# A change to a kernel

A Trainium2 kernel in raw Bass. Each change is traced through the code before it is run; then its result is given, and at the end why.

## The inputs

The reference program's inputs, by name, type and shape:

~~~text
x: float32 [64, 256, 256]
ctx_1024: float32 [64, 120, 256]
mask_Bx1xS2_bk0: bool [64, 1, 120]
L0_xattn_W_out: float32 [256, 256]
L0_xattn_scale: float32 []
L0_xattn_log_C: float32 []
L0_ffn_cn_w1: float32 [256, 256]
L0_ffn_cn_b1: float32 [256]
L0_ffn_cn_w2: float32 [256, 128]
L0_ffn_cn_b2: float32 [128]
L0_ffn_cn_w3: float32 [128, 64]
L0_ffn_cn_b3: float32 [64]
L0_ffn_cn_w4: float32 [64, 1]
L0_ffn_cn_b4: float32 [1]
L0_ffn_gc_w1: float32 [256, 128]
L0_ffn_gc_b1: float32 [128]
L0_ffn_gc_w2: float32 [128, 64]
L0_ffn_gc_b2: float32 [64]
L0_ffn_gc_w3: float32 [64, 1]
L0_ffn_gc_b3: float32 [1]
L0_ffn_adaptive_range: float32 [1]
~~~

## The kernel

This version passes the check below. Parts that the changes do not touch are left out, as marked.

~~~python
from contextlib import ExitStack
import concourse.bass as bass
from concourse import mybir
ALU = mybir.AluOpType
ACT = mybir.ActivationFunctionType
AX = mybir.AxisListType
F32 = mybir.dt.float32
F16 = mybir.dt.float16
U8 = mybir.dt.uint8
P = 128
EPS = 1e-5
MASKED = -1e30
EXP_ROOM = 64.0
F_SCALE = 256.0
W_SCALE = 256.0
TINY = 1e-30
CT_LEAST = 1e-18
def xattn_ffn_kernel(nc, x, ctx, mask, W_out, scale, log_C,
                     cn_w1, cn_b1, cn_w2, cn_b2, cn_w3, cn_b3, cn_w4, cn_b4,
                     gc_w1, gc_b1, gc_w2, gc_b2, gc_w3, gc_b3, adaptive_range, out):
    NB, S, E = x.shape
# ... lines 22 to 31 left out
    M2, M3 = cn_w2.shape[1], cn_w3.shape[1]
    G1, G2 = gc_w1.shape[1], gc_w2.shape[1]
# ... lines 34 to 47 left out
    with ExitStack() as stack:
        def sb(name, shape, dt=F32):
            return stack.enter_context(nc.sbuf_tensor(name, shape, dt))
        def sem(name):
            return stack.enter_context(nc.semaphore(name))
        ident = sb("ident", [P, P])
        parity = sb("parity", [P, 2])
        ones = sb("ones", [P, P])
        wo_t = sb("wo_t", [P, EK, E])
        w1_hl = sb("w1_hl", [P, 2, EK, E], F16)
        w1t_hl = sb("w1t_hl", [P, 2, EK, E], F16)
        w_max = sb("w_max", [P, 1])
        w_row = sb("w_row", [1, 1])
        w_inv = sb("w_inv", [P, 1])
        uv_scale = sb("uv_scale", [P, 1])
        w2 = sb("w2", [P, EK, M2])
        w3 = sb("w3", [P, M3])
        w4col = sb("w4col", [P, 1])
        w4rep = sb("w4rep", [P, 2, P])
        g1 = sb("g1", [P, EK, G1])
        g2 = sb("g2", [P, G2])
        g3col = sb("g3col", [P, 1])
        g3rep = sb("g3rep", [P, P])
# ... lines 71 to 75 left out
        scal = sb("scal", [P, 8])
        half_b4 = sb("half_b4", [P, 1])
        half_gb3 = sb("half_gb3", [P, 1])
        sign = sb("sign", [P, 1])
        c_tok = sb("c_tok", [P, 1])
        c_glob = sb("c_glob", [P, 1])
        neg_sign = sb("neg_sign", [P, 1])
# ... lines 83 to 122 left out
        w1, w1_twist, wo_in = move_u[:, :, 0:E], move_u[:, :, E:2 * E], move_v[:, :, 0:E]
# ... lines 124 to 158 left out
        L3_BANK = TR_BANK
        SMALL_AT = S
        TOKEN_AT = S + 32
        L4_BANK = X_BANK
        L4_PAIR = (0, 1)
        def banks(first, n=1):
            return ps_flat[:, first * BANK:(first + n) * BANK]
        s_w, s_wt = sem("s_w"), sem("s_wt")
        s_mask = sem("s_mask")
        s_scal = sem("s_scal")
        s_ldx = [sem(f"s_ldx{n}") for n in range(NLOAD)]
        s_ldc = [sem(f"s_ldc{n}") for n in range(NLOAD)]
        s_st = [sem(f"s_st{n}") for n in range(XR)]
        s_pool0, s_vec0, s_act0, s_pe0 = sem("s_pool0"), sem("s_vec0"), sem("s_act0"), sem("s_pe0")
        s_va = [sem(f"s_va{n}") for n in range(VR)]
        s_stats = sem("s_stats")
        s_mv = sem("s_mv")
        s_var, s_var2 = sem("s_var"), sem("s_var2")
        s_neg1, s_neg2 = sem("s_neg1"), sem("s_neg2")
        s_rstd = sem("s_rstd")
        s_qhat = sem("s_qhat")
        s_qtr, s_qt = sem("s_qtr"), sem("s_qt")
        s_ktr, s_kt = sem("s_ktr"), sem("s_kt")
        s_score = sem("s_score")
        s_tanh = sem("s_tanh")
        s_exp = sem("s_exp")
        s_pv = sem("s_pv")
        s_ot = sem("s_ot")
        s_inv = sem("s_inv")
        s_on = sem("s_on")
        s_oft = sem("s_oft")
        s_proj = sem("s_proj")
        s_y = sem("s_y")
        s_stats2, s_mv2, s_rstd2, s_fhat = sem("s_stats2"), sem("s_mv2"), sem("s_rstd2"), sem("s_fhat")
        s_ftr = sem("s_ftr")
        s_ft = sem("s_ft")
        s_sl1, s_vl1, s_ul1 = sem("s_sl1"), sem("s_vl1"), sem("s_ul1")
        s_u0 = sem("s_u0")
        s_fhi, s_flo = sem("s_fhi"), sem("s_flo")
        s_uv = sem("s_uv")
        s_side = sem("s_side")
        s_h1 = sem("s_h1")
# ... lines 201 to 207 stand in the diff
        s_ttok = sem("s_ttok")
        s_row = [sem(f"s_row{n}") for n in range(2)]
        s_coef = sem("s_coef")
        s_tw, s_fac = sem("s_tw"), sem("s_fac")
        s_glob, s_gact, s_gcs = sem("s_glob"), sem("s_gact"), sem("s_gcs")
        s_ratio = sem("s_ratio")
        s_res = sem("s_res")
        s_end_tw_dve, s_end_tw_pool = sem("s_end_tw_dve"), sem("s_end_tw_pool")
        s_end_x, s_end_coef = sem("s_end_x"), sem("s_end_coef")
        COEFS = 16
        HIGH_AT = (2, 4)
        PARTS_FIRST = 2
        LOW_LAST = {2: ((0, 0), (0, 1)), 4: ((1, 0),), 7: ((1, 1),)}
        SIDE_PRODUCTS = {3: (0, 0, 4), 4: (0, 4, 6), 5: (1, 0, 4), 6: (1, 4, 6), 7: (2, 0, 4)}
        SIDE_OUT = {4: 0, 6: 1}
        END_TW_DVE, END_TW_POOL = (0, 2), (1, 3, 4, 5, 6, 7)
        LAST = NGROUPS - 1
        PART = GROUP // 2
# ... lines 226 to 232 stand in the diff
        weight_loads = [
            (wo_in, W_out.rearrange("(k p) f -> p k f", p=P)),
            (w1, cn_w1.rearrange("(k p) f -> p k f", p=P)),
            (w2[:], cn_w2.rearrange("(k p) f -> p k f", p=P)),
            (w3[:], cn_w3),
            (w4col[0:M3, :], cn_w4), (w4col[M3:P, :], cn_w4),
            (g1[:], gc_w1.rearrange("(k p) f -> p k f", p=P)),
            (g2[:], gc_w2),
            (g3col[0:G2, :], gc_w3),
            (b1[:, 0:1], col(cn_b1[0:P])), (b1[:, 1:2], col(cn_b1[P:E])),
            (b2[:], col(cn_b2)),
            (b3[0:M3, :], col(cn_b3)), (b3[M3:P, :], col(cn_b3)),
            (gb1[:], col(gc_b1)),
            (gb2[0:G2, :], col(gc_b2)),
        ]
        scalar_loads = [(scal[:, n:n + 1], one.partition_broadcast(P))
                        for n, one in enumerate((scale, log_C, cn_b4, gc_b3, adaptive_range))]
        weight_loads += scalar_loads[2:]
        n_weights = 16 * (len(weight_loads) - 2)
        def slots():
            for i in range(-2, NB + LAG):
                yield "attention", i
                done = i - LAG
                if done >= 0 and (done + 1) % GROUP == 0:
                    yield "ffn", done // GROUP
        def end_source(n, t):
            return xy[:, (NB - GROUP + n) % XR, t * E:(t + 1) * E]
        def end_twisted(n, t):
            return v_t[:].rearrange("p k (b e) -> p (k b) e", e=TT * E)[:, n, t * E:(t + 1) * E]
        def end_x(n, t):
            return f_t[:].rearrange("p k (b e) -> p (k b) e", e=TT * E)[:, n, t * E:(t + 1) * E]
        def after_ffn(i):
            return i >= GROUP + LAG and (i - LAG) % GROUP == 0
        def ahead_in_slot(i):
            if i < GROUP + LAG:
                return i + 2 if i >= 0 else None
            at = (i - LAG) % GROUP
            return None if at in (0, 1, 4) else i + 3 if at < 4 else i + 2
        def ahead_in_ffn(g):
            early = g * GROUP + GROUP + LAG
            return [b for b in range(early + 2, early + 5) if b < NB]
        def groups_before(i):
# ... lines 275 to 286 left out
        def _(eng):
# ... lines 288 to 317 left out
                            eng.dma_start(tok_c[:, cyc, one:one + 1], coup[0:1, turn % 2, at:at + P]) \
                               .then_inc(s_row[turn % 2], 16)
            late = []
            for kind, i in slots():
                if kind != "attention":
                    for b in ahead_in_ffn(i)[2:]:
                        load(b)
                    coupling_rows(i)
                    late = list(range(i * GROUP, (i + 1) * GROUP))
                    continue
                if i == -2:
                    load(0)
                    eng.dma_start(mask_u8[:], mask.rearrange("b a k -> b (a k)")).then_inc(s_mask, 16)
                    for dst, src in scalar_loads[:2]:
                        eng.dma_start(dst, src).then_inc(s_scal, 16)
                    load(1)
                    load(2)
                    load_values(0)
                    for dst, src in weight_loads[:2]:
                        eng.dma_start(dst, src).then_inc(s_wt, 16)
                    for dst, src in weight_loads[2:]:
                        eng.dma_start(dst, src).then_inc(s_w, 16)
                elif 0 <= i + 4 < NB and i >= -1 and not after_ffn(i):
                    load(i + 4)
                for b in late[:1]:
                    store(b)
                late = late[1:]
                if 0 < i + 2 < NB:
                    load_values(i + 2)
            for b in late:
                store(b)
            for n in range(XR):
                eng.wait_ge(s_st[n], 16 * (NB // XR))
        @block.gpsimd
        def _(eng):
            eng.memset(ident[:], 0.0).then_inc(s_pool0, 1)
            eng.memset(sign[:], 1.0).then_inc(s_pool0, 1)
            eng.wait_ge(s_pool0, 2)
            eng.affine_select(out=ident[:], in_=ident[:], compare_op=ALU.not_equal, fill=1.0, base=0,
                              pattern=[[-1, P]], channel_multiplier=1).then_inc(s_pool0, 1)
            eng.affine_select(out=sign[:], in_=sign[:], compare_op=ALU.is_ge, fill=-1.0, base=P // 2 - 1,
                              pattern=[[0, 1]], channel_multiplier=-1).then_inc(s_pool0, 1)
            eng.memset(ones[:], 1.0).then_inc(s_pool0, 1)
# ... lines 361 to 366 stand in the diff
                eng.tensor_scalar(var1[:, at, :], mv1[:, at, :, 1], EPS, None, ALU.add).then_inc(s_var, 1)
                eng.tensor_scalar(neg1[:, at, :], mv1[:, at, :, 0], -1.0, None, ALU.mult).then_inc(s_neg1, 1)
                eng.wait_ge(s_var, b + 1)
                eng.tensor_tensor(rstd1[:, at, :], var1[:, at, :], minus_half[:], ALU.pow).then_inc(s_rstd, 1)
            def query_hat(b):
                at = b % QR
                if b >= QR:
                    eng.wait_ge(s_qtr, b - QR + 1)
                eng.wait_ge(s_rstd, b + 1)
                eng.wait_ge(s_neg1, b + 1)
                for t in range(TT):
                    eng.tensor_scalar(q_hat[:, at, t, :], xy[:, b % XR, t * E:(t + 1) * E],
                                      neg1[:, at, t:t + 1], rstd1[:, at, t:t + 1],
                                      ALU.add, ALU.mult).then_inc(s_qhat, 1)
            def norm_2_scale(b):
                at = b % XR
                eng.wait_ge(s_mv2, 2 * (b + 1))
                eng.tensor_scalar(var2[:, b % 2, :], mv2[:, b % 2, :, 1], EPS, None, ALU.add).then_inc(s_var2, 1)
                eng.tensor_scalar(neg2[:, at, :], mv2[:, b % 2, :, 0], -1.0, None, ALU.mult).then_inc(s_neg2, 1)
                eng.wait_ge(s_var2, b + 1)
                eng.tensor_tensor(rstd2[:, at, :], var2[:, b % 2, :], minus_half[:], ALU.pow).then_inc(s_rstd2, 1)
            def norm_2(b):
                at = b % XR
                eng.wait_ge(s_neg2, b + 1)
                if b:
                    eng.wait_ge(s_ftr, b)
                eng.wait_ge(s_rstd2, b + 1)
                for t in range(TT):
                    eng.tensor_scalar(f_hat[:, t, :], xy[:, at, t * E:(t + 1) * E],
                                      neg2[:, at, t:t + 1], rstd2[:, at, t:t + 1],
                                      ALU.add, ALU.mult).then_inc(s_fhat, 1)
            def coefficients(g):
                done = COEFS * g
                for parity_row in s_row:
                    eng.wait_ge(parity_row, 16 * CB * TT * (UPDATES // 2) * (g + 1))
                eng.wait_ge(s_gcs, g + 1)
                eng.wait_ge(s_tw, TT * GROUP * g)
                eng.wait_ge(s_fac, TT * GROUP * g)
                first = g * GROUP % XR
                def step(needs, out, *args, scalar=False):
                    nonlocal count
                    eng.wait_ge(s_coef, done + needs)
                    (eng.tensor_scalar if scalar else eng.tensor_tensor)(out, *args).then_inc(s_coef, 1)
# ... lines 410 to 420 left out
                step(0, both, both, c_tok[:, 0:1], 1.0, ALU.mult, ALU.mult, scalar=True)
# ... lines 422 to 432 left out
                step(0, c3, tok_th[:], c_tok[:, 0:1], 1.0, ALU.mult, ALU.mult, scalar=True)
# ... lines 434 to 436 left out
                step(11, a3_r[:], co_a3[:], c3b2[:], ALU.subtract)
# ... lines 438 to 450 left out
            def x_part(b):
                for t in range(TT):
                    one = t * GROUP + b % GROUP
                    eng.wait_ge(s_tw, TT * b + t + 1)
                    eng.tensor_scalar(xy[:, b % XR, t * E:(t + 1) * E], xy[:, b % XR, t * E:(t + 1) * E],
                                      x_fac[:, one:one + 1], x_add[:, one:one + 1],
                                      ALU.mult, ALU.add).then_inc(s_fac, 1)
            def low_half(g, chunk, k):
                number = CHUNKS * g + chunk
                eng.wait_ge(s_fhi, number + 1)
                tok, slot = slice(chunk * CT, (chunk + 1) * CT), number % 2
                eng.tensor_tensor(f_hl[:, slot, 1, k], f_t[:, k, tok], f_hl[:, slot, 0, k], ALU.subtract) \
                   .then_inc(s_flo, 1)
            late = []
            for kind, i in slots():
                if kind == "ffn":
                    ahead = ahead_in_ffn(i)
                    for k in range(EK):
                        low_half(i, 2, k)
                    for b in ahead[:2]:
                        query_scale(b)
                        query_hat(b)
                    for k in range(EK):
                        low_half(i, 3, k)
                    for b in ahead[2:]:
                        query_scale(b)
                        query_hat(b)
                    late = list(range(i * GROUP, (i + 1) * GROUP))
                    continue
                new = ahead_in_slot(i)
                if i == -2:
                    for b in range(2):
                        query_scale(b)
                        query_hat(b)
                if place(i) == PARTS_FIRST:
                    for b in late[:1]:
                        twisted_part(b)
                        x_part(b)
                    late = late[1:]
                if 0 <= i - LAG < NB:
                    norm_2_scale(i - LAG)
                    norm_2(i - LAG)
# ... lines 493 to 498 stand in the diff
                    for b in late[:2] if after_ffn(i) else late[:1]:
                        twisted_part(b)
                        x_part(b)
                    late = late[2:] if after_ffn(i) else late[1:]
                for chunk, k in LOW_LAST.get(place(i), ()):
                    low_half((i - LAG) // GROUP, chunk, k)
            coefficients(LAST)
            for n in END_TW_POOL:
                eng.wait_ge(s_end_coef, COEFS_END * (n // PART) + 6)
                eng.wait_ge(s_mvu, EK * (UPDATES * LAST + CHUNKS + n % CHUNKS + 1))
                for t in range(TT):
                    one = t * GROUP + n
                    eng.tensor_scalar(end_twisted(n, t), end_source(n, t),
                                      neg2[:, (NB - GROUP + n) % XR, t:t + 1], b3_r[:, one:one + 1],
                                      ALU.add, ALU.mult).then_inc(s_end_tw_pool, 1)
        @block.vector
        def _(eng):
            eng.wait_ge(s_pool0, 4)
            for odd in range(2):
                eng.tensor_reduce(parity[:, odd:odd + 1],
                                  ident[:].rearrange("p (a j d) -> p a j d", j=2, d=DH)[:, :, odd, :],
                                  AX.XY, ALU.max).then_inc(s_vec0, 1)
            eng.wait_ge(s_mask, 16)
            eng.tensor_copy(mask_f[:], mask_u8[:]).then_inc(s_vec0, 1)
            def attention_constants():
                eng.wait_ge(s_scal, 32)
                eng.tensor_scalar(u_scale[:], scal[:, 0:1], 1.0 / DH ** 0.5, None, ALU.mult) \
                   .then_inc(s_vec0, 1)
                eng.wait_ge(s_act0, 1)
                eng.tensor_scalar(shift[:], clip[:], -EXP_ROOM, 0.0, ALU.add, ALU.max).then_inc(s_vec0, 1)
                eng.wait_ge(s_pe0, 1)
                eng.wait_ge(s_vec0, 5)
                eng.tensor_scalar(exp_bias[:], banks(TR_BANK)[0:KEYS, 0:NB], MASKED, shift[0:KEYS, 0:1],
                                  ALU.mult, ALU.subtract).then_inc(s_vec0, 1)
            def first_constants():
                eng.wait_ge(s_pool0, 7)
                eng.wait_ge(s_wt, 32)
                eng.memset(w4rep[:], 0.0).then_inc(s_vec0, 1)
                eng.tensor_scalar(neg_sign[:], sign[:], -1.0, None, ALU.mult).then_inc(s_vec0, 1)
# ... lines 538 to 561 stand in the diff
                eng.wait_ge(s_pe0, 3)
                eng.tensor_reduce(w_row[:], banks(SIDE_BANK)[0:1, 0:P], AX.X, ALU.max).then_inc(s_vec0, 1)
            def scale_weights():
                eng.wait_ge(s_pe0, 4)
                eng.tensor_scalar(w_max[:], banks(SIDE_BANK)[:, 0:1], TINY, None, ALU.max).then_inc(s_vec0, 1)
# ... lines 567 to 586 stand in the diff
                    eng.wait_ge(s_mv, 2 * b)
                for t in range(TT):
                    eng.bn_stats(stats1[:, t, :], xy[:, b % XR, t * E:(t + 1) * E]).then_inc(s_stats, 1)
                if b >= QR:
                    eng.wait_ge(s_qhat, 2 * (b - QR + 1))
                for t in range(TT):
                    eng.wait_ge(s_stats, 2 * b + t + 1)
                    eng.bn_aggr(mv1[:, b % QR, t, :], stats1[:, t, :]).then_inc(s_mv, 1)
            def queries_out(b):
                eng.wait_ge(s_qtr, b + 1)
                if b >= 2:
                    eng.wait_ge(s_score, 2 * (b - 1))
                eng.tensor_copy(q_t[:, b % 2].rearrange("p k q -> p (k q)"), banks(TR_BANK)).then_inc(s_qt, 1)
            def keys_out(b):
                eng.wait_ge(s_ktr, b + 1)
                eng.tensor_tensor(k_t[:, b % 2].rearrange("p o k n -> p o (k n)"),
                                  banks(TR_BANK)[:, 0:EK * KEYS].unsqueeze(1).to_broadcast([P, 2, EK * KEYS]),
                                  parity[:].unsqueeze(2).to_broadcast([P, 2, EK * KEYS]), ALU.mult).then_inc(s_kt, 1)
            def attn_out(b, n):
                eng.wait_ge(s_pv, 2 * b + n + 1)
                if b >= 2:
                    eng.wait_ge(s_on, b - 1)
                eng.transpose(o_t[:, b % 2, 2 * n:2 * n + 2].rearrange("p c q r -> p (c q r)"),
                              banks(PV_BANK)).then_inc(s_ot, 1)
            def divide(b):
                eng.wait_ge(s_ot, 2 * (b + 1))
                if b:
                    eng.wait_ge(s_on, b)
                eng.reciprocal(inv_sum[:], o_t[:, b % 2, :, :, DH]).then_inc(s_inv, 1)
                if b:
                    eng.wait_ge(s_oft, b)
                eng.wait_ge(s_inv, b + 1)
                eng.tensor_tensor(o_n[:].rearrange("p q k a d -> p (k a) q d"), o_t[:, b % 2, :, :, 0:DH],
                                  inv_sum[:].unsqueeze(3).to_broadcast([P, NG, QB, DH]), ALU.mult).then_inc(s_on, 1)
            def attn_features(b):
                eng.wait_ge(s_on, b + 1)
                if b:
                    eng.wait_ge(s_proj, TT * b)
                eng.transpose(of_t[:].rearrange("p k (q i) -> p q k i", i=SQ),
                              o_n[:].rearrange("p q k a d -> p q k (a d)")).then_inc(s_oft, 1)
            def residual(b):
                eng.wait_ge(s_proj, TT * (b + 1))
                eng.tensor_tensor(xy[:, b % XR, :], xy[:, b % XR, :], banks(X_BANK), ALU.add).then_inc(s_y, 1)
# ... lines 630 to 647 left out
            def side_out(g, m):
                eng.wait_ge(s_vec0, N_SPLIT)
# ... lines 650 to 706 left out
                        one = slice(chunk * CT + b * S, chunk * CT + (b + 1) * S)
                        eng.wait_ge(s_mvu, CB * turn + b + 1)
                        eng.scalar_tensor_tensor(f_t[:, :, one], move[:, :, b * S:(b + 1) * S], ct_safe[:, 0:1],
                                                 f_t[:, :, one], ALU.mult, ALU.add).then_inc(s_upd, 1)
            def combine(b):
                eng.wait_ge(s_fac, TT * (b + 1))
                eng.wait_ge(s_tw, TT * (b + 1))
                q = E // 4
                y = xy[:, b % XR, :].rearrange("p (t a q) -> p t a q", t=TT, q=q)
                other = twisted[:, b % 2].rearrange("p t (a q) -> p t a q", q=q)
                eng.tensor_tensor(y[:, :, 0:4:3, :], y[:, :, 0:4:3, :], other[:, :, 2:0:-1, :], ALU.add).then_inc(s_res, 1)
                eng.tensor_tensor(y[:, :, 1:3, :], y[:, :, 1:3, :], other[:, :, 3::-3, :], ALU.subtract).then_inc(s_res, 1)
            def end_combine(n):
                if n in END_TW_DVE:
                    eng.wait_ge(s_end_tw_dve, TT * (END_TW_DVE.index(n) + 1))
                else:
                    eng.wait_ge(s_end_tw_pool, TT * (END_TW_POOL.index(n) + 1))
                eng.wait_ge(s_end_x, TT * (n + 1))
                q = E // 4
                y = xy[:, (NB - GROUP + n) % XR, :].rearrange("p (t a q) -> p t a q", t=TT, q=q)
                x_part = f_t[:].rearrange("p k (b t a q) -> p (k b) t a q", t=TT, a=4, q=q)[:, n]
                other = v_t[:].rearrange("p k (b t a q) -> p (k b) t a q", t=TT, a=4, q=q)[:, n]
                eng.tensor_tensor(y[:, :, 0:4:3, :], x_part[:, :, 0:4:3, :], other[:, :, 2:0:-1, :], ALU.add) \
                   .then_inc(s_res, 1)
                eng.tensor_tensor(y[:, :, 1:3, :], x_part[:, :, 1:3, :], other[:, :, 3::-3, :], ALU.subtract) \
                   .then_inc(s_res, 1)
            late = []
            for kind, i in slots():
                if kind == "attention":
                    new, nxt, here, old = ahead_in_slot(i), i + 1, i - 1, i - 2
                    if i == -2:
                        stats(0)
                        attention_constants()
                        stats(1)
                    if 0 <= here < NB:
                        attn_out(here, 0)
                    if 0 <= nxt < NB:
                        queries_out(nxt)
                    if new is not None and 2 <= new < NB:
                        stats(new)
                    if not after_ffn(i):
                        for b in late[:1]:
# ... lines 749 to 754 stand in the diff
                        largest_weight()
                    if place(i) in SIDE_OUT:
                        side_out((i - LAG) // GROUP, SIDE_OUT[place(i)])
                    if 0 <= here < NB:
                        attn_out(here, 1)
                        divide(here)
                        attn_features(here)
                    if 0 <= old < NB:
                        residual(old)
                        stats_2(old)
                    if after_ffn(i):
                        for b in late[:1]:
                            combine(b)
# ... lines 768 to 782 stand in the diff
                    high_half(i, 2)
# ... lines 784 to 794 stand in the diff
                    for p in range(CHUNKS, UPDATES):
                        update_u(i, p)
                    late = list(range(i * GROUP, (i + 1) * GROUP))
            def end_coefficients(half):
                done = COEFS_END * half
                some = slice(half * PART, (half + 1) * PART)
                first = LAST * GROUP % XR + half * PART
                def part(buf):
                    return buf.rearrange("p (t b) -> p t b", b=GROUP)[:, :, some]
                by_batch = c_batch[:, some].unsqueeze(1).to_broadcast([P, TT, PART])
                neg_mean = neg2[:, first:first + PART, :].rearrange("p b t -> p t b")
                c3 = part(tok_c[:, CYCLES - 1, :])
                eng.wait_ge(s_coef, COEFS * LAST + COEFS_BOTH)
                eng.wait_ge(s_ttok, LAST + half + 1)
                eng.tensor_scalar(c3, part(tok_th[:]), c_tok[:, 0:1], None, ALU.mult).then_inc(s_end_coef, 1)
                eng.wait_ge(s_end_coef, done + 1)
                eng.tensor_tensor(c3, c3, by_batch, ALU.add).then_inc(s_end_coef, 1)
                eng.wait_ge(s_end_coef, done + 2)
                eng.tensor_tensor(part(c3b2[:]), c3, part(co_b3[:]), ALU.mult).then_inc(s_end_coef, 1)
                eng.tensor_tensor(part(c3a2[:]), c3, part(co_a3[:]), ALU.mult).then_inc(s_end_coef, 1)
                eng.wait_ge(s_end_coef, done + 3)
                eng.tensor_tensor(part(a3_r[:]), part(co_a3[:]), part(c3b2[:]), ALU.subtract).then_inc(s_end_coef, 1)
                eng.wait_ge(s_end_coef, done + 4)
                eng.tensor_tensor(part(b3_r[:]), part(co_b3[:]), part(c3a2[:]), ALU.add).then_inc(s_end_coef, 1)
                eng.wait_ge(s_end_coef, done + 5)
                eng.tensor_scalar(part(x_fac[:]), part(a3_r[:]), 1.0, None, ALU.add).then_inc(s_end_coef, 1)
                eng.tensor_tensor(part(x_add[:]), part(a3_r[:]), neg_mean, ALU.mult).then_inc(s_end_coef, 1)
            eng.wait_ge(s_mvu, EK * UPDATES * NGROUPS)
            end_coefficients(0)
            eng.wait_ge(s_end_coef, 6)
            for n in END_TW_DVE:
                for t in range(TT):
                    one = t * GROUP + n
                    eng.tensor_scalar(end_twisted(n, t), end_source(n, t),
                                      neg2[:, (NB - GROUP + n) % XR, t:t + 1], b3_r[:, one:one + 1],
                                      ALU.add, ALU.mult).then_inc(s_end_tw_dve, 1)
            end_coefficients(1)
            for n in range(GROUP):
                end_combine(n)
        @block.scalar
        def _(eng):
            eng.wait_ge(s_scal, 32)
            eng.activation(clip[:], scal[:, 1:2], ACT.Exp).then_inc(s_act0, 1)
# ... lines 838 to 857 left out
            def gelu1(g, p, halves=range(EK)):
# ... lines 859 to 861 left out
                for m in halves:
                    if cyc == 0 and chunk == 0:
                        eng.wait_ge(s_w, n_weights)
# ... lines 865 to 874 left out
            def twisted_out(g, chunk, m):
                tok = slice(chunk * CT, (chunk + 1) * CT)
                eng.wait_ge(s_vec0, N_SPLIT)
# ... lines 878 to 904 left out
            def tanh4(g, p):
# ... lines 906 to 914 left out
                eng.activation(coup[:, turn % 2, :].rearrange("p (b s) -> p b s", b=CB), source, ACT.Tanh, scale=0.5,
                               bias=half_b4[:, 0:1]).then_inc(s_th, 1)
            def end_token_tanh(half):
# ... lines 918 to 920 left out
                eng.activation(tok_th[:].rearrange("p (t b) -> p t b", b=GROUP)[:, :, some],
                               banks(END_TOKEN_BANKS[half])[:, 0:GT].rearrange("p (t b) -> p t b", b=GROUP)[:, :, some],
                               ACT.Tanh, scale=0.5, bias=half_b4[:, 0:1]).then_inc(s_ttok, 1)
# ... lines 924 to 930 left out
            def token_tanh(g):
                eng.wait_ge(s_ztok, CHUNKS * (g + 1))
                eng.wait_ge(s_coef, COEFS * g)
                eng.activation(tok_th[:], banks(TR_BANK)[:, TOKEN_AT:TOKEN_AT + GT], ACT.Tanh, scale=0.5,
                               bias=half_b4[:, 0:1]).then_inc(s_ttok, 1)
            eng.wait_ge(s_vec0, N_BIAS)
            for kind, i in slots():
# ... lines 938 to 954 left out
                else:
# ... lines 956 to 962 left out
                    eng.activation(gh2[0:G2, :], glob[0:G2, GROUP:2 * GROUP], ACT.Gelu, bias=gb2[0:G2, 0:1]) \
# ... lines 964 to 970 left out
                    eng.activation(gth[:], glob[:, 2 * GROUP:3 * GROUP], ACT.Tanh, scale=0.5,
                                   bias=half_gb3[:, 0:1]).then_inc(s_gact, 1)
# ... lines 973 to 1026 left out
        def _(eng):
# ... lines 1028 to 1046 left out
            def largest_spread():
                eng.wait_ge(s_pool0, 7)
                eng.wait_ge(s_vec0, N_ROW)
                eng.matmul(banks(SIDE_BANK)[:, 0:1], ones[0:1, :], w_row[:], start=True, stop=True).then_inc(s_pe0, 1)
# ... lines 1051 to 1086 left out
                last.then_inc(s_score, 1)
            def weighted_values(b, n):
                eng.wait_ge(s_exp, 2 * b + n + 1)
                eng.wait_ge(s_va[b % VR], 16 * (b // VR + 1))
                if after_ffn(b + 1) and n == 0:
                    eng.wait_ge(s_h2, PASSES * groups_before(b + 1) - 1)
                if 2 * b + n:
                    eng.wait_ge(s_ot, 2 * b + n)
                for c in (2 * n, 2 * n + 1):
                    for j in range(HG):
                        h = n * HALF + 2 * j + c % 2
                        last = eng.matmul(banks(PV_BANK)[j * SLOT:(j + 1) * SLOT, (c % 2) * S:(c % 2 + 1) * S],
                                          va[:, b % VR, h, :], probs[:, b % 2, h, :], start=True, stop=True,
                                          tile_position=(0, j * SLOT))
                last.then_inc(s_pv, 1)
            def project(b, t):
                eng.wait_ge(s_oft, b + 1)
                if t == 0:
                    if b == 0:
                        eng.wait_ge(s_vec0, N_WO)
                    else:
                        eng.wait_ge(s_y, b)
                    if after_ffn(b + 2):
                        eng.wait_ge(s_th, UPDATES * groups_before(b + 2))
                for k in range(EK):
                    last = eng.matmul(banks(X_BANK)[:, t * E:(t + 1) * E], of_t[:, k, t * P:(t + 1) * P],
                                      wo_t[:, k, :], start=(k == 0), stop=(k == EK - 1))
                last.then_inc(s_proj, 1)
            def norm_to_features(b):
                eng.wait_ge(s_fhat, 2 * (b + 1))
                nxt = b + LAG + 1
                if nxt < NB:
                    eng.wait_ge(s_kt, nxt + 1)
                else:
                    eng.wait_ge(s_ft, 2 * b)
                for k in range(EK):
                    for t in range(TT):
                        last = eng.transpose(banks(TR_BANK)[:, k * S + t * P:k * S + (t + 1) * P],
                                             f_hat[:, t, k * P:(k + 1) * P], ident[:])
                last.then_inc(s_ftr, 1)
            PRODUCTS = [(w, f, k) for w, f in ((0, 0), (1, 0), (0, 1)) for k in range(EK)]
            def layer1_side(g, block, first, end):
# ... lines 1129 to 1135 stand in the diff
                    elif g:
                        eng.wait_ge(s_h2, PASSES * g)
                for n in range(first, end):
                    w, f, k = PRODUCTS[n]
                    if f == 1:
                        eng.wait_ge(s_flo, EK * number + k + 1)
                    last = eng.matmul(banks(SIDE_BANK), w1t_hl[:, w, k, m * P:(m + 1) * P], halves[:, f, k, :],
                                      start=(n == 0), stop=(n == len(PRODUCTS) - 1))
                if end == len(PRODUCTS):
                    last.then_inc(s_sl1 if block < EK else s_vl1, 1)
            def layer1_twisted(g, chunk, m):
                number = CHUNKS * g + chunk
                halves = f_hl[:, number % 2]
                eng.wait_ge(s_flo, EK * (number + 1))
                if chunk == 1:
                    eng.wait_ge(s_tanh, 2 * min(GROUP * g + GROUP + LAG, NB))
                else:
                    eng.wait_ge(s_uv, uv_done(g, chunk - 2) + m + 1)
                for n, (w, f, k) in enumerate(PRODUCTS):
                    last = eng.matmul(banks(V_BANKS[m]), w1t_hl[:, w, k, m * P:(m + 1) * P], halves[:, f, k, :],
                                      start=(n == 0), stop=(n == len(PRODUCTS) - 1))
                last.then_inc(s_vl1, 1)
            def layer1_straight(g, chunk, m):
# ... lines 1159 to 1164 stand in the diff
                else:
                    eng.wait_ge(s_h1, EK * (PASSES * g + chunk - 1) + m + 1)
                    eng.wait_ge(s_uv, uv_done(g, chunk - 2) + EK + m + 1)
                for n, (w, f, k) in enumerate(PRODUCTS):
                    last = eng.matmul(banks(U_BANKS[m]), w1_hl[:, w, k, m * P:(m + 1) * P], halves[:, f, k, :],
                                      start=(n == 0), stop=(n == len(PRODUCTS) - 1))
                last.then_inc(s_ul1, 1)
            def layer2(g, p, halves=range(EK)):
                n = PASSES * g + p
                bank = L2_BANKS[p % 2]
                if p >= 2:
                    if halves[0] == 0:
                        eng.wait_ge(s_h2, n - 1)
                else:
                    eng.wait_ge(s_ot, 2 * min(GROUP * g + GROUP + LAG - 1, NB))
                    eng.wait_ge(s_side, EK * (g + 1))
                    if p == 1:
                        eng.wait_ge(s_uv, uv_done(g, 0) + 1)
                for k in halves:
                    eng.wait_ge(s_h1, EK * n + k + 1)
                    last = eng.matmul(banks(bank), w2[:, k, :], h1[:, p % 2, k, :], start=(k == 0), stop=(k == EK - 1))
                if halves[-1] == EK - 1:
                    last.then_inc(s_l2, 1)
            def layer3(g, p):
                n = PASSES * g + p
                eng.wait_ge(s_h2, n + 1)
                eng.wait_ge(s_h3, n)
                eng.wait_ge(s_gact, 3 * (g + 1))
                for b in range(CB):
                    last = eng.matmul(banks(L3_BANK)[b * M3:(b + 1) * M3, 0:S], w3[:],
                                      h2[:, p % 2, b * S:(b + 1) * S], start=True, stop=True,
                                      tile_position=(0, b * M3))
                last.then_inc(s_l3, 1)
            def layer4(g, p):
                turn = UPDATES * g + p
                eng.wait_ge(s_h3, PASSES * g + p + 1)
                if p == 0:
                    eng.wait_ge(s_y, min(GROUP * g + GROUP + LAG - 2, NB))
                else:
                    eng.wait_ge(s_th, turn)
                if paired(p):
                    eng.wait_ge(s_uv, uv_done(g, CHUNKS - 1))
                for b in range(CB):
                    rows = slice(b * M3, (b + 1) * M3)
                    if paired(p):
                        last = eng.matmul(banks(L4_PAIR[b])[:, 0:S], w4rep[rows, b, :], h3[rows, p % 2, :],
                                          start=True, stop=True, tile_position=(b * M3, 0))
                    else:
                        last = eng.matmul(banks(L4_BANK)[:, b * S:(b + 1) * S], w4rep[:, b, :], h3[:, p % 2, :],
                                          start=True, stop=True)
                last.then_inc(s_l4, 1)
            def token_output(g, p):
                chunk, n = slot_of(p)[1], PASSES * g + p
                eng.wait_ge(s_h3, n + 1)
                for t in range(TT):
                    at = t * GROUP + chunk * CB + (TOKEN_AT if g < LAST else 0)
                    bank = TR_BANK if g < LAST else END_TOKEN_BANKS[chunk * CB // PART]
                    last = eng.matmul(banks(bank)[:, at:at + CB], h3[:, p % 2, t * P:(t + 1) * P],
                                      w4rep[:, :, 0], start=True, stop=True)
                last.then_inc(s_ztok, 1)
            def global_net(g, layer):
# ... lines 1226 to 1230 left out
                else:
                    eng.wait_ge(s_gact, 3 * g + layer)
                    if layer == 1:
                        last = eng.matmul(dst[0:G2, GROUP:2 * GROUP], g2[:], gh1[:], start=True, stop=True)
                    else:
                        last = eng.matmul(dst[:, 2 * GROUP:3 * GROUP], g3rep[0:G2, :], gh2[0:G2, :],
# ... lines 1237 to 1352 left out
~~~

## The check

Each version is built for the chip and then run in the instruction-level simulator with its race detector on. The run must end, and the outputs must be finite and agree with the reference within bounds. A version can fail by a data race, a semaphore race, a deadlock, NaN or inf, wrong values, a read of memory that it has not written, or a refusal by the build. The simulator fills memory that was never written with NaN and refuses most reads of bytes that still belong to an earlier tile. The race detector takes semaphore waits and drains, with what follows from them, as order. Queue order serves between TensorE's matmuls and transposes, except in the row-tile case below; on another engine it does not order a compute instruction's write after an earlier compute instruction's read, whatever the distance. It also counts as data races, when nothing orders them, two engines on one PSUM bank and 32-partition quadrant, reads included; two matmuls from different row tiles of one tiling mode into one bank and quadrant; and two Pool instructions in which different Q7 cores both read or both write the same 16 partitions, the cores being counted from each operand's start partition. A wait on an engine's compute instruction covers its earlier compute instructions. Most reads of SBUF or PSUM bytes last written under another tensor's name are refused, padding included.

## Change 1, to the kernel above

~~~diff
--- before.py
+++ after.py
@@ -201,7 +201,7 @@
         s_l2, s_h2 = sem("s_l2"), sem("s_h2")
         s_l3, s_h3 = sem("s_l3"), sem("s_h3")
         s_l4, s_th = sem("s_l4"), sem("s_th")
-        s_ct = sem("s_ct")
+        s_ct, s_const = sem("s_ct"), sem("s_const")
         s_mvu, s_upd = sem("s_mvu"), sem("s_upd")
         s_mvv, s_vupd = sem("s_mvv"), sem("s_vupd")
         s_ztok = sem("s_ztok")
@@ -226,7 +226,8 @@
         END_TOKEN_BANKS = (2, 3)
         COEFS_BOTH, COEFS_END = 8, 8
         N_PARITY, N_MASK, N_BIAS, N_MAX, N_WO, N_ROW, N_SPREAD = 2, 3, 6, 9, 10, 11, 12
-        N_TWIST, N_CTOK, N_HIGH, N_SPLIT = 17, 24, 26, 28
+        N_SCALE, N_SIDE, N_SPLIT = 14, 16, 18
+        N_CONST, N_TWIST = 5, 8
         block = stack.enter_context(nc.Block())
         def col(ap):
             return ap.rearrange("(p a) -> p a", a=1)
@@ -361,6 +362,20 @@
             eng.memset(va[:], 1.0).then_inc(s_pool0, 1)
             eng.memset(minus_half[:], -0.5).then_inc(s_pool0, 1)
             eng.wait_ge(s_pool0, 7)
+            def weight_constants():
+                eng.wait_ge(s_w, n_weights)
+                eng.wait_ge(s_vec0, 7)
+                eng.tensor_scalar(half_b4[:], scal[:, 2:3], 0.5, None, ALU.mult).then_inc(s_const, 1)
+                eng.tensor_scalar(half_gb3[:], scal[:, 3:4], 0.5, None, ALU.mult).then_inc(s_const, 1)
+                eng.tensor_scalar(g3rep[0:G2, :], ones[0:G2, :], g3col[0:G2, 0:1], None, ALU.mult).then_inc(s_const, 1)
+                eng.tensor_scalar(w4rep[0:M3, 0, :], ones[0:M3, :], w4col[0:M3, 0:1], None, ALU.mult).then_inc(s_const, 1)
+                eng.tensor_scalar(w4rep[M3:P, 1, :], ones[M3:P, :], w4col[M3:P, 0:1], None, ALU.mult).then_inc(s_const, 1)
+            def scaled_weights():
+                eng.wait_ge(s_vec0, N_SCALE)
+                eng.tensor_scalar(w1, w1, w_inv[:, 0:1], W_SCALE, ALU.mult, ALU.mult).then_inc(s_const, 1)
+                eng.wait_ge(s_const, N_CONST + 1)
+                eng.tensor_scalar(w1_twist[:, 1, :], w1[:, 0, :], sign[:, 0:1], None, ALU.mult).then_inc(s_const, 1)
+                eng.tensor_scalar(w1_twist[:, 0, :], w1[:, 1, :], neg_sign[:, 0:1], None, ALU.mult).then_inc(s_const, 1)
             def query_scale(b):
                 at = b % QR
                 eng.wait_ge(s_mv, 2 * (b + 1))
@@ -493,6 +508,10 @@
                 if new is not None and 2 <= new < NB:
                     query_scale(new)
                     query_hat(new)
+                if i == 1:
+                    weight_constants()
+                if i == 2:
+                    scaled_weights()
                 if after_ffn(i):
                     coefficients(groups_before(i) - 1)
                 if place(i) != PARTS_FIRST:
@@ -538,24 +557,17 @@
                 eng.tensor_reduce(w_max[:], w1, AX.XY, ALU.max, apply_absolute_value=True).then_inc(s_vec0, 1)
                 eng.wait_ge(s_pe0, 2)
                 eng.tensor_copy(wo_t[:].rearrange("p k e -> p (k e)"), banks(X_BANK)).then_inc(s_vec0, 1)
-            def weight_constants():
+            def coupling_constants():
                 eng.wait_ge(s_w, n_weights)
-                eng.tensor_scalar(half_b4[:], scal[:, 2:3], 0.5, None, ALU.mult).then_inc(s_vec0, 1)
-                eng.tensor_scalar(half_gb3[:], scal[:, 3:4], 0.5, None, ALU.mult).then_inc(s_vec0, 1)
-                eng.tensor_scalar(g3rep[0:G2, :], ones[0:G2, :], g3col[0:G2, 0:1], None, ALU.mult).then_inc(s_vec0, 1)
-                eng.wait_ge(s_vec0, 7)
-                eng.tensor_scalar(w4rep[0:M3, 0, :], ones[0:M3, :], w4col[0:M3, 0:1], None, ALU.mult).then_inc(s_vec0, 1)
-                eng.tensor_scalar(w4rep[M3:P, 1, :], ones[M3:P, :], w4col[M3:P, 0:1], None, ALU.mult).then_inc(s_vec0, 1)
-                eng.tensor_scalar(c_tok[:], scal[:, 4:5], 0.3, None, ALU.mult).then_inc(s_vec0, 1)
-                eng.tensor_scalar(c_glob[:], scal[:, 4:5], 0.7, None, ALU.mult).then_inc(s_vec0, 1)
-            def coupling_constants():
-                eng.wait_ge(s_vec0, N_CTOK)
+                eng.tensor_scalar(c_tok[:], scal[:, 4:5], 0.3, None, ALU.mult).then_inc(s_ct, 1)
+                eng.tensor_scalar(c_glob[:], scal[:, 4:5], 0.7, None, ALU.mult).then_inc(s_ct, 1)
+                eng.wait_ge(s_ct, 1)
                 eng.tensor_scalar(ct_square[:], c_tok[:], c_tok[:, 0:1], None, ALU.mult).then_inc(s_ct, 1)
-                eng.wait_ge(s_ct, 1)
+                eng.wait_ge(s_ct, 3)
                 eng.tensor_scalar(ct_least[:], ct_square[:], CT_LEAST ** 2, 2 * CT_LEAST, ALU.is_lt, ALU.mult).then_inc(s_ct, 1)
-                eng.wait_ge(s_ct, 2)
+                eng.wait_ge(s_ct, 4)
                 eng.tensor_tensor(ct_safe[:], c_tok[:], ct_least[:], ALU.add).then_inc(s_ct, 1)
-                eng.wait_ge(s_ct, 3)
+                eng.wait_ge(s_ct, 5)
                 eng.tensor_scalar(ct_neg[:], ct_safe[:], -1.0, None, ALU.mult).then_inc(s_ct, 1)
                 eng.reciprocal(ct_inv[:], ct_safe[:]).then_inc(s_ct, 1)
             def largest_weight():
@@ -567,20 +579,16 @@
                 eng.wait_ge(s_vec0, N_SPREAD)
                 eng.reciprocal(w_inv[:], w_max[:]).then_inc(s_vec0, 1)
                 eng.tensor_scalar(uv_scale[:], w_max[:], 1.0 / (F_SCALE * W_SCALE), None, ALU.mult).then_inc(s_vec0, 1)
-                eng.wait_ge(s_vec0, N_SPREAD + 1)
-                eng.tensor_scalar(w1, w1, w_inv[:, 0:1], W_SCALE, ALU.mult, ALU.mult).then_inc(s_vec0, 1)
-                eng.wait_ge(s_vec0, N_SPREAD + 3)
-                eng.tensor_scalar(w1_twist[:, 1, :], w1[:, 0, :], sign[:, 0:1], None, ALU.mult).then_inc(s_vec0, 1)
-                eng.tensor_scalar(w1_twist[:, 0, :], w1[:, 1, :], neg_sign[:, 0:1], None, ALU.mult) \
-                   .then_inc(s_vec0, 1)
-            def high_weights():
+            def split_twisted():
+                eng.wait_ge(s_const, N_TWIST)
+                eng.tensor_copy(w1t_hl[:, 0], w1_twist).then_inc(s_vec0, 1)
+                eng.wait_ge(s_vec0, N_SCALE + 1)
+                eng.tensor_tensor(w1t_hl[:, 1], w1_twist, w1t_hl[:, 0], ALU.subtract).then_inc(s_vec0, 1)
+            def high_straight():
                 eng.tensor_copy(w1_hl[:, 0], w1).then_inc(s_vec0, 1)
-                eng.wait_ge(s_vec0, N_TWIST)
-                eng.tensor_copy(w1t_hl[:, 0], w1_twist).then_inc(s_vec0, 1)
-            def low_weights():
-                eng.wait_ge(s_vec0, N_HIGH)
+            def low_straight():
+                eng.wait_ge(s_vec0, N_SIDE + 1)
                 eng.tensor_tensor(w1_hl[:, 1], w1, w1_hl[:, 0], ALU.subtract).then_inc(s_vec0, 1)
-                eng.tensor_tensor(w1t_hl[:, 1], w1_twist, w1t_hl[:, 0], ALU.subtract).then_inc(s_vec0, 1)
             def stats(b):
                 eng.wait_ge(s_ldx[b % NLOAD], 16 * (b // NLOAD + 1))
                 if b:
@@ -749,6 +757,8 @@
                             combine(b)
                     if place(i) in HIGH_AT:
                         high_half((i - LAG) // GROUP, HIGH_AT.index(place(i)))
+                    if i == 2:
+                        scale_weights()
                     if 0 <= nxt < NB:
                         keys_out(nxt)
                     if i == 1:
@@ -768,15 +778,12 @@
                     late = late[1:]
                     if i == 0:
                         first_constants()
-                    if i == 2:
-                        scale_weights()
                     if i == 3:
-                        weight_constants()
-                        coupling_constants()
+                        split_twisted()
                     if i == 4:
-                        high_weights()
+                        high_straight()
                     if i == 5:
-                        low_weights()
+                        low_straight()
                 else:
                     for m in range(EK):
                         straight_first_out(i, m)
@@ -784,11 +791,13 @@
                     for b in ahead_in_ffn(i):
                         stats(b)
                     high_half(i, 3)
+                    if i == 0:
+                        coupling_constants()
                     eng.wait_ge(s_gact, 3 * (i + 1))
                     eng.wait_ge(s_coef, COEFS * i)
                     eng.tensor_scalar(c_batch[:], gth[:], c_glob[:, 0:1], 0.1, ALU.mult, ALU.add).then_inc(s_gcs, 1)
                     eng.wait_ge(s_gcs, i + 1)
-                    eng.wait_ge(s_ct, 5)
+                    eng.wait_ge(s_ct, 7)
                     eng.tensor_scalar(r_batch[:], c_batch[:], ct_inv[:, 0:1], None, ALU.mult).then_inc(s_ratio, 1)
                     for p in range(CHUNKS):
                         update_both(i, p)
@@ -1129,7 +1138,8 @@
                 number, m = CHUNKS * g + block // EK, block % EK
                 halves = f_hl[:, number % 2]
                 if first == 0:
-                    eng.wait_ge(s_vec0, N_SPLIT)
+                    eng.wait_ge(s_vec0, N_SIDE)
+                    eng.wait_ge(s_const, N_CONST)
                     eng.wait_ge(s_fhi, number + 1)
                     if block:
                         eng.wait_ge(s_side, EK * g + block)
@@ -1159,6 +1169,7 @@
                 number = CHUNKS * g + chunk
                 halves = f_hl[:, number % 2]
                 if chunk == 0:
+                    eng.wait_ge(s_vec0, N_SPLIT)
                     eng.wait_ge(s_tanh, 2 * min(GROUP * g + GROUP + LAG, NB))
                 elif chunk == 1:
                     eng.wait_ge(s_u0, EK * g + m + 1)
~~~

### Trace

1. The hunks in order.
- Hunk 1 declares the semaphore `s_const`.
- Hunk 2 sets N_SCALE 14, N_SIDE 16, N_SPLIT 18, N_CONST 5, N_TWIST 8, and drops N_CTOK and N_HIGH.
- Hunk 3 adds Pool functions `weight_constants` (`half_b4`, `half_gb3`, `g3rep`, `w4rep`) and `scaled_weights` (`w1`, `w1_twist`), counted on `s_const`.
- Hunk 4 calls them in Pool slots 1 and 2.
- Hunk 5 moves `c_tok` and `c_glob` into `coupling_constants`, counted on `s_ct`, and shifts the waits.
- Hunk 6 shortens `scale_weights` and adds `split_twisted`, `high_straight`, `low_straight` (`w1t_hl`, `w1_hl`).
- Hunks 7 and 8 call `scale_weights` earlier in slot 2 and the splits in slots 3, 4, 5.
- Hunk 9 calls `coupling_constants` in the first ffn slot; the `r_batch` wait becomes `s_ct` 7.
- Hunk 10 makes `layer1_side` wait on N_SIDE and N_CONST.
- Hunk 11 makes `layer1_straight` wait on N_SPLIT.

2. Count of `s_vec0`. Parity 1-2, mask 3, attention constants 4-6, memset of `w4rep` 7, `neg_sign` 8, `w_max` reduce 9, `wo_t` 10, `w_row` 11, `w_max` clamp 12, `w_inv` 13, `uv_scale` 14, `split_twisted` 15-16, `high_straight` 17, `low_straight` 18. This matches N_SCALE 14, N_SIDE 16, N_SPLIT 18. The wait `N_SCALE + 1` = 15 guards the read of `w1t_hl[:, 0]`, and `N_SIDE + 1` = 17 guards the read of `w1_hl[:, 0]`. Only VectorE increments this semaphore.

3. Count of `s_const`. `weight_constants` gives 1-5, the scaling of `w1` 6, the twists 7-8. `eng.wait_ge(s_const, N_CONST + 1)` orders the twists after the scaling. `eng.wait_ge(s_const, N_TWIST)` in `split_twisted` orders all VectorE reads of `w1` and `w1_twist`, since slots 4 and 5 come behind that wait. The inputs `w_inv` (13) and `neg_sign` (8), and VectorE's earlier read of `w1` (9), are covered by `eng.wait_ge(s_vec0, N_SCALE)`. `ones` and `sign` are covered by `eng.wait_ge(s_pool0, 7)`. The memset of `w4rep` is covered by `eng.wait_ge(s_vec0, 7)`.

4. Count of `s_ct`. `c_tok` 1, `c_glob` 2, `ct_square` 3, `ct_least` 4, `ct_safe` 5, `ct_neg` 6, `ct_inv` 7. The waits are 1, 3, 4, 5 and 7, each equal to the producer's number. Is `c_glob` complete before `c_batch` reads it? The wait for 3 already includes increment 2. Pool's reads of `c_tok` stand behind `eng.wait_ge(s_gcs, g + 1)`.

5. Can the new cross waits form a cycle? Pool slot 1 needs `s_vec0` 7 from VectorE slot 0, and `s_w` from DMAs that the Sync engine issues in slot -2. Pool slot 2 needs 14 from `scale_weights`, which waits on `s_pe0` 4 from `largest_spread`. That matmul needs N_ROW from VectorE slot 1. `scale_weights` now precedes `keys_out(3)` in slot 2. The position of `largest_spread` in the TensorE schedule is left out, so this link is not decided. VectorE slot 3 needs `s_const` 8 from Pool slot 2, which of VectorE's slots needs only earlier ones. The printed lines show no cycle.

6. Consumers of the moved constants. TensorE reads `w4rep` and `g3rep` in the ffn slot, behind `eng.wait_ge(s_const, N_CONST)` in `layer1_side`. ScalarE's `token_tanh` reads `half_b4` behind `s_ztok`, which TensorE raises after that wait. The waits before the other reads of `half_b4` and `half_gb3` are left out. `layer1_side` reads only `w1t_hl`, complete at 16; `w1_hl` is read behind the new N_SPLIT wait. `side_out` and `twisted_out` wait on N_SPLIT, still the last count.

7. Legality on Pool. All new operands are fp32 SBUF tensors, none in PSUM. The pairs of operations are mult alone and mult with mult. The slices start at partition 0 or M3. `w1` and `w1_twist` are views of `move_u`, written by DMA under that name and covered through `first_constants` (`s_wt` 32, count 9).

8. The value of M3. The load `(w4col[M3:P, :], cn_w4)` fills P − M3 rows from the same source as `w4col[0:M3, :]`, so M3 = 64. The last two instructions of `weight_constants` therefore cover partitions 0-63 and 64-127.

9. Neighbours in `weight_constants`. The five instructions run with no wait between them.
- First: reads `scal[:, 2:3]`, writes `half_b4`, all 128 partitions from 0.
- Second: reads `scal[:, 3:4]`, writes `half_gb3`, from 0. The bytes differ from the first.
- Third: reads `ones[0:G2, :]` and `g3col`, from 0.
- Fourth: reads `ones[0:64, :]` and `w4col[0:64]`, writes `w4rep[0:64, 0, :]`.
- Fifth: reads `ones[64:128, :]` and `w4col[64:128]`, writes `w4rep[64:128, 1, :]`.

10. Do different Q7 cores read or write the same 16 partitions? The Trainium skill's page "GPSIMD Engine Reference" states that consecutive Pool instructions are no barrier between cores. The check counts cores from each operand's start partition. The third and fourth instructions both read `ones` from partition 0, so core 0 takes 0-15 in both, and likewise upward: the same cores. The fifth starts at 64, so core 0 takes 64-79, core 1 takes 80-95, up to core 3 on 112-127. On the tensors `ones`, `w4col` and `w4rep`, the fourth touches only 0-63, and the third touches `ones[0:G2]`. G2 is `gc_w2.shape[1]`, which is 64.

11. The full-width neighbours of the fifth instruction. The first and second read and write partitions 64-79 with core 4, while the fifth reads and writes 64-79 with core 0. No wait on `s_const` lies between them. The check's rule names "the same 16 partitions" and does not demand the same bytes. Under that wording, cores 4 and 0 both read partitions 64-79 and both write them, unordered. Earlier Pool work adds more pairs: `query_hat(3)` directly before runs on all 128 partitions, and the waits on `s_w` and `s_vec0` 7 do not cover it. After the fifth, `x_part` or the next slot's `query_scale` again run on 128 partitions from 0 with no wait on `s_const` 5. The first Pool wait that covers it is `N_CONST + 1` in slot 2, after the scaling of `w1` has been issued.

12. Were such pairs present before? Every printed Pool instruction of the earlier version starts at partition 0, so each 16-partition group stayed with one core. The instruction on `M3:P` ran on VectorE, where the rule has no force. Moving it to Pool creates the first operand with a start other than 0.

13. Weighing. The counts on `s_vec0`, `s_const` and `s_ct` agree with every wait, and no printed line gives a deadlock or wrong values. The fault is the Pool instruction on `w4rep[M3:P, 1, :]`, whose cores 0-3 share partitions 64-127 with cores 4-7 of unordered neighbours. It arises in slot 1 on every schedule. The remaining doubt is whether the detector also requires overlapping bytes, in which case the pair would not count, G2 being 64. The forecast is a data race.

Verdict before the run: it fails with a data race (chance of passing: 30 in 100).

### Result

The version failed with a data race.

~~~text
RaceCondition: Serialization hazard (Pool instruction with Q7 core 4 reading SBUF partitions 64-79 then Pool instruction with Q7 core 0 reading SBUF partitions 64-79): the earlier instruction is Pool instruction #34 and engine Pool is only synchronized with Pool instructions through #30 when the current instruction issues; two Q7 cores both reading, or both writing, the same 16 SBUF partitions at the same time can corrupt data and hang the Pool engine (seen on trn2 hardware). Make the Pool engine wait for the earlier instruction's completion before it issues the current one.
Earlier instruction:
I-1023 :  PL TensorScalarPtr out=[dt.float32@half_gb3_set:[[1, 128], [1, 1]]] in=[dt.float32@scal_set+3:[[8, 128], [1, 1]], 0.5] op0=AluOpType.mult reverse0=False op1=AluOpType.bypass reverse1=False apply_transpose=False is_tensor_scalar_addr=False is_scalar_tensor_tensor=False is_tensor_tensor_scan=False negate_second_output=False  update:S[s_const]++1
Current instruction:
I-1026 :  PL TensorScalarPtr out=[dt.float32@w4rep_set+16512:[[256, 64], [1, 128]]] in=[dt.float32@ones_set+8192:[[128, 64], [1, 128]], dt.float32@w4col_set+64:[[1, 64], [1, 1]]] op0=AluOpType.mult reverse0=False op1=AluOpType.bypass reverse1=False apply_transpose=False is_tensor_scalar_addr=False is_scalar_tensor_tensor=False is_tensor_tensor_scan=False negate_second_output=False  update:S[s_const]++1
~~~

## Trying a fix

Step 11 found this: instruction #34 is its second one, writing `half_gb3`, and core 4 against core 0 on partitions 64-79 is its pair with the write to `w4rep[M3:P, 1, :]`. Pool must wait on `s_const` before that instruction and after it, keeping the work on Pool.

~~~diff
--- before.py
+++ after.py
@@ -370,5 +370,7 @@
                 eng.tensor_scalar(g3rep[0:G2, :], ones[0:G2, :], g3col[0:G2, 0:1], None, ALU.mult).then_inc(s_const, 1)
                 eng.tensor_scalar(w4rep[0:M3, 0, :], ones[0:M3, :], w4col[0:M3, 0:1], None, ALU.mult).then_inc(s_const, 1)
+                eng.wait_ge(s_const, N_CONST - 1)
                 eng.tensor_scalar(w4rep[M3:P, 1, :], ones[M3:P, :], w4col[M3:P, 0:1], None, ALU.mult).then_inc(s_const, 1)
+                eng.wait_ge(s_const, N_CONST)
             def scaled_weights():
                 eng.wait_ge(s_vec0, N_SCALE)
~~~

The wait for 4 covers every earlier Pool instruction, `query_hat(3)` included; the wait for 5 holds back every later one. Both counts come from instructions already issued on Pool, so neither wait can deadlock, and no total changes. The other printed Pool operands start at partition 0. The remaining risk is a hidden fault: `scale_weights` now precedes `keys_out(3)`, while the place of `largest_spread` is left out, as are some readers of the moved constants. Chance of passing: 83 in 100.

The patched version passed the check.

The run confirms that the two waits clear the race, and that the doubts about `largest_spread` and the left-out readers hid no failure in the check; it was not run on a chip. The patch cures the fault and keeps the work on Pool. It gives up the overlap of Pool's cores on both sides of the fifth instruction. Neither wait was tested alone, and no other printed place needs mending.

## Why change 1 failed

The deciding rule comes from the check and the message: two Q7 cores that both read, or both write, the same 16 partitions without order are a hazard, whatever the bytes. Before the change the line on `w4rep[M3:P, 1, :]` ran on VectorE, outside that rule.

The message says such overlap can corrupt data and hang Pool on trn2.

The trace in hindsight. Step 11 decided it. One sentence of it is false: the first Pool wait that covers the fifth instruction is not `N_CONST + 1`. `query_scale(4)` runs earlier in slot 2, and its `eng.wait_ge(s_var, b + 1)` waits on a Pool instruction issued after the fifth, so by the check's rule it covers the fifth too, if no wait of `norm_2_scale` did so before. Full-width Pool instructions are still issued ahead of that wait, so the hazard stands. The step also names `x_part` among the work that next follows the fifth instruction, but `late` is empty until the first ffn slot, so `x_part` does not run in slot 1 or 2; `query_scale(4)` does follow. Step 7 is loose: of the two views only `w1` is loaded by DMA, while `w1_twist` is written by `scaled_weights`. The result settles the doubt of step 13: overlapping bytes are not required, since the earlier instruction reads `scal` and the later one reads `ones` and `w4col`; G2 plays no part. The further pairs of step 11 with later full-width Pool work are closed in the patched version by `eng.wait_ge(s_const, N_CONST)`. Steps 5 and 6 rested on left-out lines, the place of `largest_spread` and the ScalarE waits, and said so; the patched version's pass shows no failure from either. Step 12 covered printed Pool lines only.

To carry over. When an instruction whose operands start at a partition other than 0 is moved to Pool, count its cores from that start. Then check that waits or explicit drains order it against each Pool instruction, before or after it, in which a different core reads 16 partitions that it also reads, or writes 16 partitions that it also writes, even where the tensors differ. Full-width instructions from partition 0 are such neighbours here.
